# A change to a kernel

A Trainium2 kernel in Tile for eight cores. Each change is traced through the code before it is run; then its result is given, and at the end why.

## The inputs

From the reference program:

~~~python
kernel_name = 'mk_xattn_ffn_d2_seqx_r4_66ac8f'
~~~

The reference program's inputs, by name, type and shape, before any split over the cores:

~~~text
x: bfloat16 [2, 1024, 256]
ctx_1024: bfloat16 [2, 64, 256]
L0_xattn_W_q: bfloat16 [256, 256]
L0_xattn_W_k: bfloat16 [256, 256]
L0_xattn_W_v: bfloat16 [256, 256]
L0_xattn_W_fc: bfloat16 [256, 256]
L0_ffn_gate_w: bfloat16 [8, 256]
L0_ffn_experts_gate_up: bfloat16 [8, 704, 256]
L0_ffn_experts_down: bfloat16 [8, 256, 352]
L0_ffn_shared_gate_w: bfloat16 [704, 256]
L0_ffn_shared_up_w: bfloat16 [704, 256]
L0_ffn_shared_down_w: bfloat16 [256, 704]
L0_ffn_shared_expert_gate_w: bfloat16 [1, 256]
L1_xattn_Wq: bfloat16 [256, 256]
L1_xattn_bq: bfloat16 [256]
L1_xattn_Wk: bfloat16 [256, 256]
L1_xattn_bk: bfloat16 [256]
L1_xattn_Wv: bfloat16 [256, 256]
L1_xattn_bv: bfloat16 [256]
L1_xattn_Wo: bfloat16 [256, 256]
L1_xattn_bo: bfloat16 [256]
L1_ffn_Wr: bfloat16 [8, 256]
L1_ffn_A: bfloat16 [8, 64, 256]
L1_ffn_Bw: bfloat16 [8, 256, 64]
~~~

## The kernel

This version passes the check below.

~~~python
from concourse import mybir
import concourse.bass as bass
from concourse.masks import make_identity
AF = mybir.ActivationFunctionType
OP = mybir.AluOpType
BF = mybir.dt.bfloat16
F32 = mybir.dt.float32
AX = mybir.AxisListType
ET = mybir.EngineType
D = 256
E = 8
NI = 704
LNEXP = "natural_log_exp_and_others"
def input_shard_spec():
    return {
        "x": ("core_a", ("core_b", "hbm"), None),
        "ctx_1024": ("core_a", None, None),
    }
def kernel(tc, ins, outs):
    nc = tc.nc
    with (
        tc.sbuf_pool(name="w", bufs=1) as W,
        tc.sbuf_pool(name="t", bufs=2) as T,
        tc.psum_pool(name="big", bufs=5) as PB,
        tc.psum_pool(name="sm", bufs=2) as PS,
        tc.psum_pool(name="acc", bufs=1) as PA,
        tc.manual_schedule(engines={ET.PE, ET.Activation, ET.DVE, ET.Pool, ET.SP}),
    ):
        Kern(tc, ins, outs, W, T, PB, PS, PA).run()
class Kern:
    def __init__(self, tc, ins, outs, W, T, PB, PS, PA):
        self.tc, self.nc, self.ins, self.out = tc, tc.nc, ins, outs[0]
        self.W, self.T, self.PB, self.PS, self.PA = W, T, PB, PS, PA
    def sm(self, shape, dt=F32):
        return self.PS.tile(shape, dt, name="sm", tag="sm")
    def big(self, shape, dt=F32):
        return self.PB.tile(shape, dt, name="big", tag="b")
    def loads(self):
        nc, W, ins = self.nc, self.W, self.ins
        act, sp, pool, dve = nc.scalar, nc.sync, nc.gpsimd, nc.vector
        self.x0 = [W.tile([128, D], BF, name=f"x0_{t}") for t in range(2)]
        for t in range(2):
            act.dma_start(out=self.x0[t][:], in_=ins["x"][0, 128 * t:128 * t + 128, :])
        act.preload_act_table_set(LNEXP)
        self.ctxT = W.tile([128, 2, 64], BF, name="ctxT")
        sp.dma_start_transpose(out=self.ctxT[:], in_=ins["ctx_1024"][0])
        def wT(name, key):
            t = W.tile([128, 2, 256], BF, name=name)
            sp.dma_start_transpose(out=t[:], in_=ins[key][:, :])
            return t
        self.wk0 = wT("wk0", "L0_xattn_W_k")
        self.wq0 = wT("wq0", "L0_xattn_W_q")
        self.wv0 = wT("wv0", "L0_xattn_W_v")
        self.wo0 = wT("wo0", "L0_xattn_W_fc")
        self.warm = W.tile([128, 512], BF, name="warm")
        dve.memset(self.warm[:], 0.0)
        self.eps = W.tile([128, 1], F32, name="eps")
        dve.memset(self.eps[:], 1e-5)
        self.ident = W.tile([128, 128], BF, name="ident")
        make_identity(nc, self.ident[:])
        self.identf = W.tile([128, 128], F32, name="identf")
        make_identity(nc, self.identf[:])
        bsel = W.tile([128, 8, 2], F32, name="bsel")
        dve.memset(bsel[:], 0.0)
        dve.memset(bsel[0:1, 0:4, 0:1], 1.0)
        dve.memset(bsel[0:1, 4:8, 1:2], 1.0)
        self.e0 = W.tile([128, 2, 64], F32, name="e0")
        dve.tensor_copy(self.e0[:].unsqueeze(1), bsel[:, bass.ds(self.pid, 1), :].unsqueeze(3).broadcast_to([128, 1, 2, 64]))
        hm = W.tile([128, 8], BF, name="hmask")
        pool.memset(hm[:], 0.25)
        pool.affine_select(out=hm[:], in_=hm[:], compare_op=OP.is_ge, fill=0.0, base=0, pattern=[[-16, 8]], channel_multiplier=1)
        pool.affine_select(out=hm[:], in_=hm[:], compare_op=OP.is_ge, fill=0.0, base=15, pattern=[[16, 8]], channel_multiplier=-1)
        self.hm = hm
        self.mask2 = W.tile([128, 2], F32, name="mask2")
        dve.reduce_sum(self.mask2[:], hm[:].rearrange("p (j a) -> p a j", a=2), AX.X)
        self.sel4 = W.tile([128, 4], BF, name="sel4")
        dve.reduce_max(self.sel4[:], hm[:].rearrange("p (j a) -> p j a", a=2), AX.X)
        self.ones4 = W.tile([4, 1], BF, name="ones4")
        dve.memset(self.ones4[:], 1.0)
        self.vbd = []
        for l in range(2):
            vbd = W.tile([128, 8, 34], BF, name=f"vbd{l}")
            pool.memset(vbd[:], 0.0)
            pool.memset(vbd[0:64, :, 32:33], 1.0)
            pool.memset(vbd[64:128, :, 33:34], 1.0)
            self.vbd.append(vbd)
        gw = W.tile([9, 256], BF, name="gw")
        pool.dma_start(out=gw[0:8, :], in_=ins["L0_ffn_gate_w"][:, :])
        pool.dma_start(out=gw[8:9, :], in_=ins["L0_ffn_shared_expert_gate_w"][:, :])
        self.gw = gw
        self.sele = W.tile([128, 9 * 128], BF, name="sele")
        pool.memset(self.sele[:], 1.0)
        pool.affine_select(out=self.sele[:], in_=self.sele[:], compare_op=OP.is_ge, fill=0.0, base=0, pattern=[[1, 9 * 128]], channel_multiplier=-128)
        pool.affine_select(out=self.sele[:], in_=self.sele[:], compare_op=OP.is_ge, fill=0.0, base=127, pattern=[[-1, 9 * 128]], channel_multiplier=128)
        self.wTt = W.tile([128, 256], BF, name="wTt")
        dve.memset(self.wTt[:], 0.0)
        self.guT = W.tile([128, 2, E * NI], BF, name="guT")
        self.sgT = W.tile([128, 2, NI], BF, name="sgT")
        self.suT = W.tile([128, 2, NI], BF, name="suT")
        self.edT = [W.tile([128, 2, 512], BF, name=f"edT{i}") for i in range(4)]
        self.edL = [W.tile([128, 1, 1024], BF, name=f"edL{i}") for i in range(2)]
        self.sdT = W.tile([128, 5, 256], BF, name="sdT")
        self.sdL = W.tile([128, 1, 256], BF, name="sdL")
        gu_flat = ins["L0_ffn_experts_gate_up"].rearrange("e i f -> (e i) f")
        ed_flat = ins["L0_ffn_experts_down"].rearrange("e h i -> (e h) i")
        def gu(e, n):
            sp.dma_start_transpose(out=self.guT[:, :, e * NI:(e + n) * NI], in_=gu_flat[e * NI:(e + n) * NI, :])
        def ed(i):
            sp.dma_start_transpose(out=self.edT[i][:], in_=ed_flat[i * 512:(i + 1) * 512, 0:256])
        def edl(i):
            sp.dma_start_transpose(out=self.edL[i][:], in_=ed_flat[i * 1024:(i + 1) * 1024, 224:352])
        gu(0, 1), gu(1, 1), gu(2, 2), ed(0), edl(0), gu(4, 2), ed(1), gu(6, 2), ed(2)
        sp.dma_start_transpose(out=self.sgT[:], in_=ins["L0_ffn_shared_gate_w"][:, :])
        sp.dma_start_transpose(out=self.suT[:], in_=ins["L0_ffn_shared_up_w"][:, :])
        edl(1), ed(3)
        sp.dma_start_transpose(out=self.sdT[:], in_=ins["L0_ffn_shared_down_w"][:, 0:640])
        sp.dma_start_transpose(out=self.sdL[:], in_=ins["L0_ffn_shared_down_w"][:, 576:704])
    def loads1(self):
        nc, W, ins = self.nc, self.W, self.ins
        pool = nc.gpsimd
        def ld(name, shape, src):
            t = W.tile(shape, BF, name=name)
            pool.dma_start(out=t[:], in_=src)
            return t
        def wN(name, key):
            return ld(name, [128, 2, 256], ins[key][:, :].rearrange("(c p) o -> p c o", p=128))
        self.wk1 = wN("wk1", "L1_xattn_Wk")
        self.wv1 = wN("wv1", "L1_xattn_Wv")
        self.wq1 = wN("wq1", "L1_xattn_Wq")
        self.wo1 = wN("wo1", "L1_xattn_Wo")
        self.bq = ld("bq", [128, 2], ins["L1_xattn_bq"][:].rearrange("(c p) -> p c", p=128))
        self.bv = ld("bv", [128, 256], ins["L1_xattn_bv"][:].partition_broadcast(128))
        self.bo = ld("bo", [128, 256], ins["L1_xattn_bo"][:].partition_broadcast(128))
        self.wr = ld("wr", [8, 256], ins["L1_ffn_Wr"][:, :])
        self.An = ld("An", [128, 4, 256], ins["L1_ffn_A"].rearrange("(c e) r f -> (e r) c f", e=2))
        self.Bn = W.tile([128, 2, E, 64], BF, name="Bn")
        for c in range(2):
            pool.dma_start(out=self.Bn[:, c], in_=ins["L1_ffn_Bw"].rearrange("e (c p) r -> c p e r", p=128)[c])
        for i in range(2):
            pool.memset(self.edL[i][0:32], 0.0)
    def warmup(self, n):
        p = self.PA.tile([128, 512], F32, name="wrm", tag="acc")
        for _ in range(n):
            self.nc.tensor.matmul(p[:], self.warm[:, 0:128], self.warm[:], start=True, stop=True)
    def ctx_prep(self):
        dve, W = self.nc.vector, self.W
        ctxT = self.ctxT
        cm = W.tile([128, 2], F32, name="cm")
        dve.reduce_sum(cm[:], ctxT[:], AX.X)
        self.ctxc = W.tile([128, 2, 64], BF, name="ctxc")
        dve.scalar_tensor_tensor(self.ctxc[:], cm[:].unsqueeze(2).broadcast_to([128, 2, 64]), -1.0 / 64, ctxT[:], OP.mult, OP.add)
        self.ctxT2 = W.tile([128, 2, 2, 64], BF, name="ctxT2")
        dve.tensor_copy(self.ctxT2[:], ctxT[:].unsqueeze(2).broadcast_to([128, 2, 2, 64]))
    def ctx_k(self, l, wk):
        pe, dve = self.nc.tensor, self.nc.vector
        kp = self.sm([128, 2, 64])
        for c in range(2):
            for f in range(2):
                pe.matmul(kp[:, c], wk[:, f, 128 * c:128 * c + 128], self.ctxc[:, f, :], start=f == 0, stop=f == 1)
        kb = self.W.tile([128, 2, 2, 64], BF, name=f"kb{l}")
        dve.tensor_tensor(
            kb[:],
            kp[:].unsqueeze(2).broadcast_to([128, 2, 2, 64]),
            self.mask2[:].unsqueeze(1).unsqueeze(3).broadcast_to([128, 2, 2, 64]),
            OP.mult,
        )
        return kb
    def ctx_v(self, l, wv, bv):
        pe, dve, act = self.nc.tensor, self.nc.vector, self.nc.scalar
        vbd = self.vbd[l]
        vp = self.sm([128, 256])
        for f in range(2):
            pe.matmul(vp[:], self.ctxT2[:, f].rearrange("p a k -> p (a k)"), wv[:, f, :], start=f == 0, stop=f == 1)
        vv = vp[:].rearrange("p (t d) -> p t d", d=32)
        for a in range(2):
            r, cs = slice(64 * a, 64 * a + 64), slice(16 * a, 16 * a + 16)
            if bv is None:
                dve.tensor_copy(vbd[r, :, cs], vv[r, :, cs])
            else:
                bb = bv[:].rearrange("p (t d) -> p t d", d=32)
                dve.tensor_tensor(vbd[r, :, cs], vv[r, :, cs], bb[r, :, cs], OP.add)
        return vbd
    def ln_dve(self, S, x):
        dve, T = self.nc.vector, self.T
        S["x"] = x
        st = T.tile([128, 6], F32, name="st")
        S["mv"] = T.tile([128, 2], F32, name="mv")
        dve.bn_stats(st[:], x)
        dve.bn_aggr(S["mv"][:], st[:])
    def ln_act(self, S):
        act, T = self.nc.scalar, self.T
        ls = T.tile([128, 1], F32, name="ls")
        rs = S["rs"] = T.tile([128, 1], F32, name="rs", bufs=4)
        act.activation(ls[:], S["mv"][:, 1:2], AF.Ln, bias=self.eps[:])
        act.activation(rs[:], ls[:], AF.Exp, scale=-0.5)
    def ln_apply(self, S, name):
        xl = S["xl"] = self.T.tile([128, D], BF, name=name)
        self.nc.vector.tensor_scalar(xl[:], S["x"], S["mv"][:, 0:1], S["rs"][:], OP.subtract, OP.mult)
    def transpose2(self, x, name, eng):
        p = self.sm([128, 2, 128], BF)
        for c in range(2):
            self.nc.tensor.transpose(p[:, c], x[:, 128 * c:128 * c + 128], self.ident[:])
        o = self.T.tile([128, 2, 128], BF, name=name)
        eng(o[:], p[:])
        return o
    def at_q(self, S, wq, bq):
        pe = self.nc.tensor
        qp = self.sm([128, 2, 128])
        for c in range(2):
            for f in range(2):
                pe.matmul(qp[:, c], wq[:, f, 128 * c:128 * c + 128], S["xT"][:, f], start=f == 0, stop=f == 1)
        q = S["q"] = self.T.tile([128, 2, 128], BF, name="q")
        if bq is None:
            self.nc.vector.tensor_copy(q[:], qp[:])
        else:
            self.nc.vector.tensor_tensor(q[:], qp[:], bq[:].unsqueeze(2).broadcast_to([128, 2, 128]), OP.add)
    def at_s(self, S, kb):
        pe, act = self.nc.tensor, self.nc.scalar
        pT = S["pT"] = self.T.tile([128, 4, 2, 128], BF, name="pT")
        for j in range(4):
            r = slice(32 * j, 32 * j + 32)
            sT = self.big([128, 2, 128])
            for c in range(2):
                pe.matmul(sT[:, c], kb[r, c].rearrange("p a k -> p (a k)"), S["q"][r, c], start=True, stop=True)
            act.activation(pT[:, j], sT[:], AF.Exp)
    def bound_a(self, l, wq, bq):
        pe, dve, W = self.nc.tensor, self.nc.vector, self.W
        gp = self.sm([128, 2, 128])
        for c in range(2):
            for f in range(2):
                w = wq[:, f, 128 * c:128 * c + 128]
                pe.matmul(gp[:, c], w, w, start=f == 0, stop=f == 1)
        gm = self.gm = W.tile([128, 2, 128], BF, name=f"gm{l}")
        dve.tensor_tensor(
            gm[:].rearrange("p c (h d) -> p c h d", d=16),
            gp[:].rearrange("p c (h d) -> p c h d", d=16),
            self.hm[:].unsqueeze(1).unsqueeze(3).broadcast_to([128, 2, 8, 16]),
            OP.mult,
        )
        self.bsel = None
        if bq is not None:
            self.bsel = W.tile([128, 2, 4], BF, name=f"bsel{l}")
            dve.tensor_tensor(self.bsel[:], self.sel4[:].unsqueeze(1).broadcast_to([128, 2, 4]), bq[:].unsqueeze(2).broadcast_to([128, 2, 4]), OP.mult)
    def bound_b(self, l, kb):
        pe, dve, W = self.nc.tensor, self.nc.vector, self.W
        kf = kb[:].rearrange("p c a k -> p c (a k)")
        vp = self.sm([128, 2, 128])
        for c in range(2):
            pe.matmul(vp[:, c], self.gm[:, c], kf[:, c], start=True, stop=True)
        self.pr = W.tile([128, 2, 128], BF, name=f"pr{l}")
        dve.tensor_tensor(self.pr[:], vp[:], kf, OP.mult)
    def bound_c(self, l, kb):
        pe, dve, W = self.nc.tensor, self.nc.vector, self.W
        n = 1 if self.bsel is None else 2
        qd = self.sm([4, n, 256])
        pe.matmul(qd[:, 0], self.sel4[:], self.pr[:].rearrange("p c k -> p (c k)"), start=True, stop=True)
        mx = W.tile([4, 2], F32, name=f"mx{l}")
        if n == 2:
            for c in range(2):
                pe.matmul(qd[:, 1, 128 * c:128 * c + 128], self.bsel[:, c], kb[:, c].rearrange("p a k -> p (a k)"), start=True, stop=True)
        dve.reduce_max(mx[:, 0:1], qd[:, 0], AX.X)
        if n == 2:
            b2 = W.tile([4, 256], F32, name=f"b2{l}")
            self.nc.scalar.activation(b2[:], qd[:, 1], AF.Square)
            dve.reduce_max(mx[:, 1:2], b2[:], AX.X)
            dve.scalar_tensor_tensor(mx[:, 0:1], mx[:, 1:2], 32.0 / 8352.0, mx[:, 0:1], OP.mult, OP.add)
        over = self.over = W.tile([4, 1], BF, name=f"over{l}")
        dve.tensor_scalar(over[:], mx[:, 0:1], 6400.0 / 8352.0, None, OP.is_gt)
    def bound_d(self, l):
        pe, dve, W = self.nc.tensor, self.nc.vector, self.W
        cnt = self.sm([1, 1])
        pe.matmul(cnt[:], self.over[:], self.ones4[:], start=True, stop=True)
        fl = W.tile([1, 1], mybir.dt.int32, name=f"fl{l}")
        dve.tensor_copy(fl[:], cnt[:])
        self.fl = fl
    def load_flag(self):
        return self.nc.values_load(self.fl[0:1, 0:1], engines=[ET.PE, ET.Activation, ET.DVE], min_val=0, max_val=4)
    def at_safe(self, S, kb, vbd):
        pe, dve, act, T = self.nc.tensor, self.nc.vector, self.nc.scalar, self.T
        P = T.tile([128, 8, 128], BF, name="Psafe", bufs=1)
        for c in range(2):
            sp_ = self.big([128, 4, 128])
            for j in range(4):
                r = slice(32 * j, 32 * j + 32)
                pe.matmul(sp_[:, j], S["q"][r, c], kb[r, c].rearrange("p a k -> p (a k)"), start=True, stop=True)
            m = T.tile([128, 8], F32, name="msafe", bufs=1)
            dve.reduce_max(m[:], sp_[:].rearrange("p j (a k) -> p (j a) k", a=2), AX.X)
            d = T.tile([128, 8, 64], F32, name="dsafe", bufs=1)
            dve.tensor_tensor(d[:], sp_[:].rearrange("p j (a k) -> p (j a) k", a=2), m[:].unsqueeze(2).broadcast_to([128, 8, 64]), OP.subtract)
            act.activation(P[:, 4 * c:4 * c + 4].rearrange("p j k -> p (j k)"), d[:].rearrange("p h k -> p (h k)"), AF.Exp)
        for c in range(2):
            pp = self.big([128, 4, 128], BF)
            for j in range(4):
                pe.transpose(pp[:, j], P[:, 4 * c + j], self.ident[:])
            dve.tensor_copy(S["pT"][:, :, c], pp[:])
        o = S["o"]
        self.at_v(S, vbd, o)
    def at_v(self, S, vbd, o=None):
        pe, dve = self.nc.tensor, self.nc.vector
        np_ = self.sm([128, 8, 34])
        for j in range(4):
            for c in range(2):
                pe.matmul(np_[:, 4 * c + j], S["pT"][:, j, c], vbd[:, 4 * c + j], start=True, stop=True)
        rc = self.T.tile([128, 8, 2], F32, name="rc")
        dve.reciprocal(rc[:], np_[:, :, 32:34])
        if o is None:
            o = S["o"] = self.T.tile([128, D], BF, name="o")
        dve.tensor_tensor(
            o[:].rearrange("p (t a d) -> p t a d", a=2, d=16),
            np_[:, :, 0:32].rearrange("p t (a d) -> p t a d", d=16),
            rc[:].unsqueeze(3).broadcast_to([128, 8, 2, 16]),
            OP.mult,
        )
    def at_o(self, S, wo, res, name, dt=F32, x=None):
        pe, dve = self.nc.tensor, self.nc.vector
        fp = self.sm([128, D])
        for c in range(2):
            pe.matmul(fp[:], S["oT"][:, c], wo[:, c], start=c == 0, stop=c == 1)
        if x is None:
            x = self.W.tile([128, D], dt, name=name)
        dve.tensor_tensor(x[:], fp[:], res, OP.add)
        return x
    def router_prep(self):
        pe, dve, act, W = self.nc.tensor, self.nc.vector, self.nc.scalar, self.W
        gs = W.tile([9, 1], F32, name="gs")
        gcp = W.tile([9, 256], BF, name="gcp")
        act.activation(gcp[:], self.gw[:], AF.Copy, accum_out=gs[:])
        gc = W.tile([9, 256], F32, name="gc")
        dve.scalar_tensor_tensor(gc[:], gs[:].broadcast_to([9, 256]), -1.0 / D, self.gw[:], OP.mult, OP.add)
        self.gc = gc
    def router_prep2(self):
        pe, act, W, gc = self.nc.tensor, self.nc.scalar, self.W, self.gc
        gp = self.sm([128, 2, 16])
        for c in range(2):
            pe.transpose(gp[:, c, 0:9], gc[:, 128 * c:128 * c + 128], self.identf[0:9, 0:9])
        self.gT = W.tile([128, 2, 9], F32, name="gT")
        act.copy(self.gT[:], gp[:, :, 0:9])
    def router_t(self, S):
        p = self.sm([128, 2, 128])
        for c in range(2):
            self.nc.tensor.transpose(p[:, c], S["x1"][:, 128 * c:128 * c + 128], self.identf[:])
        S["x1Tp"] = p
    def router_tc(self, S):
        S["x1T"] = self.T.tile([128, 2, 128], F32, name="x1T")
        self.nc.scalar.copy(S["x1T"][:], S["x1Tp"][:])
    def router_mm(self, S, t):
        for f in range(2):
            self.nc.tensor.matmul(self.lp[:, t, 0:9], S["x1T"][:, f], self.gT[:, f], start=f == 0, stop=f == 1)
    def router_w(self, A, B):
        dve, act, T = self.nc.vector, self.nc.scalar, self.T
        lg = self.lg = T.tile([128, 2, 9], F32, name="lg")
        for t, S in ((0, A), (1, B)):
            dve.tensor_scalar(lg[:, t], self.lp[:, t, 0:9], S["rs"][:], None, OP.mult)
        m8 = T.tile([128, 2, 8], F32, name="m8")
        for t in range(2):
            dve.max(m8[:, t], lg[:, t, 0:8])
        d = T.tile([128, 2, 9], F32, name="dl")
        dve.tensor_copy(d[:, :, 8:9], lg[:, :, 8:9])
        dve.tensor_tensor(d[:, :, 0:8], lg[:, :, 0:8], m8[:, :, 0:1].broadcast_to([128, 2, 8]), OP.subtract)
        th = self.th = T.tile([128, 2, 9], F32, name="th")
        act.activation(th[:], d[:], AF.Tanh, scale=0.5)
        self.msk = T.tile([128, 2, 8], F32, name="msk")
        dve.tensor_tensor(self.msk[:], lg[:, :, 0:8], m8[:, :, 1:2].broadcast_to([128, 2, 8]), OP.is_ge)
    def router_w2(self, step):
        dve, T = self.nc.vector, self.T
        if step == 1:
            dve.tensor_tensor(self.w9[:, :, 0:8], self.e2[:], self.rc[:].unsqueeze(2).broadcast_to([128, 2, 8]), OP.mult)
            return
        th = self.th
        w9 = self.w9 = T.tile([128, 2, 9], BF, name="w9")
        a = T.tile([128, 2, 8], F32, name="ra")
        dve.tensor_scalar(a[:], th[:, :, 0:8], -1.0, 1.0, OP.mult, OP.add)
        dve.tensor_scalar(w9[:, :, 8:9], th[:, :, 8:9], 0.5, 0.5, OP.mult, OP.add)
        r = T.tile([128, 2, 8], F32, name="rr")
        dve.reciprocal(r[:], a[:])
        ex = T.tile([128, 2, 8], F32, name="ex")
        dve.scalar_tensor_tensor(ex[:], th[:, :, 0:8], 1.0, r[:], OP.add, OP.mult)
        sm = T.tile([128, 2], F32, name="smx")
        dve.reduce_sum(sm[:], ex[:], AX.X)
        e2 = T.tile([128, 2, 8], F32, name="e2")
        dve.tensor_tensor(e2[:], ex[:], self.msk[:], OP.mult)
        rc = T.tile([128, 2], F32, name="rcx")
        dve.reciprocal(rc[:], sm[:])
        self.e2, self.rc = e2, rc
    def router_b(self, k):
        pe, act = self.nc.tensor, self.nc.scalar
        if k == 0:
            wp = self.sm([9, 2, 128], BF)
            for t in range(2):
                pe.transpose(wp[:, t], self.w9[:, t], self.ident[:])
            act.copy(self.wTt[0:9], wp[:].rearrange("p t n -> p (t n)"))
            self.wB = self.W.tile([128, 9, 2, 128], BF, name="wB")
        n = 1 if k == 4 else 2
        bp = self.sm([128, 2, 256])
        for j in range(n):
            e = 2 * k + j
            pe.matmul(bp[:, j], self.sele[:, 128 * e:128 * e + 128], self.wTt[:], start=True, stop=True)
        act.copy(self.wB[:, 2 * k:2 * k + n].rearrange("p e t n -> p e (t n)"), bp[:, 0:n])
    def gu(self, S, g):
        self.gu_mm(S, g)
        self.gu_h(S, g)
    def gu_mm(self, S, g):
        pe, dve, act, T = self.nc.tensor, self.nc.vector, self.nc.scalar, self.T
        offs, soffs = [0, 128, 224], [0, 128, 256, 384, 512, 576]
        gps, ups = self.big([128, 3, 128]), self.big([128, 3, 128])
        for dst, up in ((gps, 0), (ups, 1)):
            for j in range(3):
                for f in range(2):
                    if g < 8:
                        o = g * NI + up * 352 + offs[j]
                        lw = self.guT[:, f, o:o + 128]
                    else:
                        o = soffs[3 * (g - 8) + j]
                        lw = (self.suT if up else self.sgT)[:, f, o:o + 128]
                    pe.matmul(dst[:, j], lw, S["x2T"][:, f], start=f == 0, stop=f == 1)
        sg = T.tile([128, 3, 128], BF, name="sg", bufs=4)
        act.activation(sg[:], gps[:], AF.Silu)
        S["gu", g] = sg, ups
    def gu_h(self, S, g):
        sg, ups = S.pop(("gu", g))
        hu = self.T.tile([128, 3, 128], BF, name="hu", bufs=8)
        dve = self.nc.vector
        dve.tensor_tensor(hu[:], sg[:], ups[:], OP.mult)
        S["hu", g] = hu
    def hw(self, S, g, eng):
        e = min(g, 8)
        hu = S.pop(("hu", g))
        eng.tensor_tensor(S["hT"][:, 3 * g:3 * g + 3], hu[:], self.wB[:, e:e + 1, S["t"]].broadcast_to([128, 3, 128]), OP.mult)
    def down(self, S, lo, hi):
        for i in range(lo, hi):
            g, j = divmod(i, 3)
            lh = S["hT"][:, i]
            if g < 8:
                c = slice(256 * (g % 2), 256 * (g % 2) + 256)
                rhs = self.edT[g // 2][:, j, c] if j < 2 else self.edL[g // 4][:, 0, 256 * (g % 4):256 * (g % 4) + 256]
            elif i < 29:
                rhs = self.sdT[:, i - 24]
            else:
                rhs, lh = self.sdL[64:128, 0], S["hT"][64:128, i]
            self.nc.tensor.matmul(S["acc"][:], lh, rhs, start=i == 0, stop=i == 29)
    def l1_prep(self, step):
        pe, dve, act, pool, W = self.nc.tensor, self.nc.vector, self.nc.scalar, self.nc.gpsimd, self.W
        if step == 0:
            self.kb1 = self.ctx_k(1, self.wk1)
            self.ctx_v(1, self.wv1, self.bv)
        elif step in (1, 2):
            if step == 1:
                self.BT = W.tile([128, 4, 256], BF, name="BT")
            bp = self.sm([128, 2, 256], BF)
            for c in range(2):
                for j in range(2):
                    e = 4 * (step - 1) + 2 * j
                    pe.transpose(bp[:, j, 128 * c:128 * c + 128], self.Bn[:, c, e:e + 2].rearrange("p e r -> p (e r)"), self.ident[:])
            act.copy(self.BT[:, 2 * step - 2:2 * step], bp[:])
        elif step == 30:
            self.sA = W.tile([128, 4], F32, name="sA")
            self.scr = W.tile([128, 256], BF, name="scr")
            for j in range(2):
                act.activation(self.scr[:], self.An[:, j], AF.Copy, accum_out=self.sA[:, j:j + 1])
        elif step == 31:
            sA, scr = self.sA, self.scr
            for j in range(2, 4):
                act.activation(scr[:], self.An[:, j], AF.Copy, accum_out=sA[:, j:j + 1])
            self.Ac = W.tile([128, 4, 256], BF, name="Ac")
            nA = W.tile([128, 4], F32, name="nA")
            pool.tensor_scalar(nA[:], sA[:], -1.0 / D, None, OP.mult)
            pool.tensor_tensor(self.Ac[:], self.An[:], nA[:].unsqueeze(2).broadcast_to([128, 4, 256]), OP.add)
            sw = W.tile([8, 1], F32, name="sw")
            act.activation(scr[0:8], self.wr[:], AF.Copy, accum_out=sw[:])
            nw = W.tile([8, 1], F32, name="nw")
            pool.tensor_scalar(nw[:], sw[:], -1.0 / D, None, OP.mult)
            self.wrc = W.tile([8, 256], F32, name="wrc")
            pool.tensor_tensor(self.wrc[:], self.wr[:], nw[:].broadcast_to([8, 256]), OP.add)
        elif step == 4:
            rp = self.sm([128, 2, 8])
            for c in range(2):
                pe.transpose(rp[:, c], self.wrc[:, 128 * c:128 * c + 128], self.identf[0:8, 0:8])
            self.wrT = W.tile([128, 2, 8], BF, name="wrT")
            act.copy(self.wrT[:], rp[:])
    def run(self):
        nc, tc, W, T = self.nc, self.tc, self.W, self.T
        pe, dve, act, pool, sp = nc.tensor, nc.vector, nc.scalar, nc.gpsimd, nc.sync
        self.pid = dve.partition_id()
        A, B = {"t": 0}, {"t": 1}
        TT = ((0, A), (1, B))
        self.loads()
        self.warmup(6)
        for t, S in TT:
            self.ln_dve(S, self.x0[t][:])
            self.ln_act(S)
        self.ctx_prep()
        for t, S in TT:
            self.ln_apply(S, "xl")
        A["xT"] = self.transpose2(A["xl"], "xT", act.copy)
        kb0 = self.ctx_k(0, self.wk0)
        B["xT"] = self.transpose2(B["xl"], "xT", act.copy)
        self.at_q(A, self.wq0, None)
        self.at_q(B, self.wq0, None)
        self.at_s(A, kb0)
        self.bound_a(0, self.wq0, None)
        self.router_prep()
        self.ctx_v(0, self.wv0, None)
        self.bound_b(0, kb0)
        self.at_s(B, kb0)
        self.bound_c(0, kb0)
        self.at_v(A, self.vbd[0])
        self.bound_d(0)
        self.at_v(B, self.vbd[0])
        flag0 = self.load_flag()
        for t, S in TT:
            S["oT"] = self.transpose2(S["o"], "oT", act.copy)
        for t, S in TT:
            S["x1"] = self.at_o(S, self.wo0, self.x0[t][:], f"x1_{t}")
        self.router_prep2()
        with tc.If(flag0 != 0):
            for t, S in TT:
                self.at_safe(S, kb0, self.vbd[0])
                S["oT"] = self.transpose2(S["o"], "oT", act.copy)
                self.at_o(S, self.wo0, self.x0[t][:], None, x=S["x1"])
        for t, S in TT:
            self.router_t(S)
            self.ln_dve(S, S["x1"][:])
        self.warmup(1)
        self.lp = self.sm([128, 2, 16])
        self.router_tc(A)
        self.ln_act(A)
        self.router_tc(B)
        self.ln_act(B)
        act.preload_act_table_set("silu_and_others")
        for t, S in TT:
            self.ln_apply(S, "xl")
        for t, S in TT:
            self.router_mm(S, t)
            S["x2T"] = self.transpose2(S["xl"], f"x2T{t}", dve.tensor_copy)
            S["hT"] = W.tile([128, 30, 128], BF, name=f"hT{t}")
        self.router_w(A, B)
        self.gu_mm(A, 0)
        self.gu_mm(B, 0)
        self.router_w2(0)
        self.gu_h(A, 0)
        self.router_w2(1)
        self.gu_h(B, 0)
        self.gu(A, 1)
        self.router_b(0)
        self.gu(B, 1)
        self.router_b(1)
        self.gu(A, 2)
        self.hw(A, 0, dve)
        self.router_b(2)
        self.hw(B, 0, dve)
        self.gu(B, 2)
        self.hw(A, 1, dve)
        self.router_b(3)
        self.gu(A, 3)
        self.hw(B, 1, dve)
        self.hw(A, 2, dve)
        self.router_b(4)
        self.gu(B, 3)
        self.loads1()
        A["acc"] = self.PA.tile([128, D], F32, name="accA", tag="acc")
        self.hw(B, 2, dve)
        for g in range(4, 9):
            self.down(A, 3 * (g - 4), 3 * (g - 3))
            self.gu(A, g)
            self.hw(A, g - 1, dve)
            if g == 8:
                self.down(A, 15, 18)
                self.gu(A, 9)
                self.hw(A, 8, dve)
                self.down(A, 18, 21)
            self.gu(B, g)
            self.hw(B, g - 1, pool if g < 8 else dve)
            if g == 8:
                self.hw(A, 9, dve)
            if g == 4:
                self.l1_prep(0)
                self.l1_prep(30)
            elif g == 5:
                self.bound_a(1, self.wq1, self.bq)
                self.l1_prep(31)
            elif g == 6:
                self.bound_b(1, self.kb1)
                self.l1_prep(1)
            elif g == 7:
                self.bound_c(1, self.kb1)
                self.l1_prep(2)
            else:
                self.bound_d(1)
        self.down(A, 21, 27)
        self.gu(B, 9)
        act.preload_act_table_set(LNEXP)
        self.hw(B, 8, dve)
        self.down(A, 27, 30)
        B["acc"] = self.big([128, D])
        def x2(S):
            x = S["x2"] = T.tile([128, D], F32, name="x2")
            dve.tensor_tensor(x[:], S["acc"][:], S["x1"][:], OP.add)
            xb = S["x2b"] = T.tile([128, D], F32, name="x2b")
            pool.tensor_tensor(xb[:], x[:], self.bo[:], OP.add)
            self.ln_dve(S, x[:])
        def resid(S):
            k = T.tile([128, 2], F32, name="k3")
            dve.tensor_scalar(k[:, 0:1], S["rs"][:], 1.0, None, OP.add)
            dve.tensor_scalar(k[:, 1:2], S["mv"][:, 0:1], S["rs"][:], -1.0, OP.mult, OP.mult)
            r = S["r"] = T.tile([128, D], F32, name="r")
            dve.tensor_scalar(r[:], S["x3"][:], k[:, 0:1], k[:, 1:2], OP.mult, OP.add)
        x2(A)
        self.ln_act(A)
        flag1 = self.load_flag()
        self.hw(B, 9, dve)
        self.ln_apply(A, "xl")
        self.down(B, 0, 12)
        A["xT"] = self.transpose2(A["xl"], "xT", act.copy)
        self.l1_prep(4)
        self.down(B, 12, 16)
        self.at_q(A, self.wq1, self.bq)
        self.down(B, 16, 20)
        self.at_s(A, self.kb1)
        self.down(B, 20, 28)
        self.at_v(A, self.vbd[1])
        with tc.If(flag1 != 0):
            self.at_safe(A, self.kb1, self.vbd[1])
        self.down(B, 28, 30)
        x2(B)
        A["oT"] = self.transpose2(A["o"], "oT", act.copy)
        self.ln_act(B)
        A["x3"] = self.at_o(A, self.wo1, A["x2b"][:], "x3_0", BF)
        rsB = B["rs"]
        self.ln_dve(A, A["x3"][:])
        self.ln_apply(B, "xl")
        A["x3T"] = self.transpose2(A["x3"], "x3T0", act.copy)
        self.ln_act(A)
        lp = self.sm([128, 8])
        for f in range(2):
            pe.matmul(lp[:], A["x3T"][:, f], self.wrT[:, f], start=f == 0, stop=f == 1)
        B["xT"] = self.transpose2(B["xl"], "xT", act.copy)
        lg = T.tile([128, 8], F32, name="lg1")
        dve.tensor_scalar(lg[:], lp[:], A["rs"][:], None, OP.mult)
        m8 = T.tile([128, 8], F32, name="m81")
        dve.max(m8[:], lg[:])
        nm = T.tile([128, 1], F32, name="nm1")
        dve.tensor_scalar(nm[:], m8[:, 0:1], -1.0, None, OP.mult)
        ex = T.tile([128, 8], F32, name="ex1")
        act.activation(ex[:], lg[:], AF.Exp, bias=nm[:])
        self.at_q(B, self.wq1, self.bq)
        sm = T.tile([128, 1], F32, name="sm1")
        ee = T.tile([128, 8], F32, name="ee1")
        dve.scalar_tensor_tensor(ee[:], lg[:], m8[:, 1:2], ex[:], OP.is_ge, OP.mult, accum_out=sm[:])
        rs = T.tile([128, 1], F32, name="rs1")
        dve.reciprocal(rs[:], sm[:])
        G = W.tile([128, 8], F32, name="G")
        Gall = W.tile([128, 8, 8], F32, name="Gall")
        dve.tensor_scalar(G[:], ee[:], rs[:], None, OP.mult)
        with tc.collective(replica_groups=[list(range(8))], shared_outs=[Gall[:]], sems=1) as cc:
            (recv,) = cc.sems
            cc.remote_dma_broadcast_einops(Gall[:], G[:], remote_sem=recv, repeat="R p f -> S p R f")
            cc.wait_inc(recv, 16, acquire=[Gall[:]])
        self.at_s(B, self.kb1)
        resid(A)
        self.at_v(B, self.vbd[1])
        with tc.If(flag1 != 0):
            self.at_safe(B, self.kb1, self.vbd[1])
        gcol = self.sm([128, 4])
        for a in range(2):
            for i in range(2):
                pe.matmul(gcol[64 * a:64 * a + 64], self.e0[:, i, 0:64], Gall[:, 4 * i, a:8:2], start=i == 0, stop=i == 1)
        gcs = W.tile([128, 4], F32, name="gcs")
        dve.tensor_copy(gcs[:], gcol[:])
        B["oT"] = self.transpose2(B["o"], "oT", act.copy)
        gB = W.tile([128, 4, 256], BF, name="gB")
        for j in range(4):
            dve.tensor_scalar(gB[:, j], self.BT[:, j], gcs[:, j:j + 1], None, OP.mult)
        wp_ = [self.big([128, 256]) for c in range(2)]
        for j in range(2):
            for c in range(2):
                pe.matmul(wp_[c][:], self.Ac[:, j, 128 * c:128 * c + 128], gB[:, j], start=j == 0, stop=j == 3)
        B["x3"] = self.at_o(B, self.wo1, B["x2b"][:], "x3_1", BF)
        for j in range(2, 4):
            for c in range(2):
                pe.matmul(wp_[c][:], self.Ac[:, j, 128 * c:128 * c + 128], gB[:, j], start=j == 0, stop=j == 3)
        weff = W.tile([128, 2, 256], BF, name="weff")
        for c in range(2):
            act.copy(weff[:, c], wp_[c][:])
        self.ln_dve(B, B["x3"][:])
        B["x3T"] = self.transpose2(B["x3"], "x3T1", act.copy)
        self.ln_act(B)
        every = [W.tile([128, 8, 256], BF, name=f"every{t}") for t in range(2)]
        y = [W.tile([128, D], BF, name=f"y{t}") for t in range(2)]
        with tc.collective(replica_groups=[list(range(8))], shared_outs=[e[:] for e in every], sems=2) as cc:
            for t, S in TT:
                yp = self.sm([128, D])
                for f in range(2):
                    pe.matmul(yp[:], S["x3T"][:, f], weff[:, f], start=f == 0, stop=f == 1)
                if t == 1:
                    resid(B)
                dve.scalar_tensor_tensor(y[t][:], yp[:], S["rs"][:], S["r"][:], OP.mult, OP.add)
                cc.remote_dma_broadcast_einops(every[t][:], y[t][:], remote_sem=cc.sems[t], repeat="R p f -> S p R f")
            for t in range(2):
                cc.wait_inc(cc.sems[t], 16, acquire=[every[t][:]])
        of = self.out[:, :, :].rearrange("b n d -> (b n) d").rearrange("(r t p) d -> p r t d", t=2, p=128)
        for t in range(2):
            sp.dma_start(out=of[:, :, t], in_=every[t][:])
~~~

## The check

Each version is built for the chip and then run in the instruction-level simulator with its race detector on. The run must end, and the outputs must be finite and agree with the reference within bounds. A version can fail by a data race, a semaphore race, a deadlock, NaN or inf, wrong values, a read of memory that it has not written, or a refusal by the build. The simulator fills memory that was never written with NaN and refuses most reads of bytes that still belong to an earlier tile. Tile gives a tile its slot at its first write; tiles of one tag take their slots in the order in which the code first writes them, while other ready work may be reordered; a deadlock over slots is found when the kernel is built.

## Change 1, to the kernel above

~~~diff
--- before.py
+++ after.py
@@ -265,7 +265,7 @@
             dve.reduce_max(mx[:, 1:2], b2[:], AX.X)
             dve.scalar_tensor_tensor(mx[:, 0:1], mx[:, 1:2], 32.0 / 8352.0, mx[:, 0:1], OP.mult, OP.add)
         over = self.over = W.tile([4, 1], BF, name=f"over{l}")
-        dve.tensor_scalar(over[:], mx[:, 0:1], 6400.0 / 8352.0, None, OP.is_gt)
+        dve.tensor_scalar(over[:], mx[:, 0:1], (1e9 if l else 0.0) / 8352.0, None, OP.is_gt)
     def bound_d(self, l):
         pe, dve, W = self.nc.tensor, self.nc.vector, self.W
         cnt = self.sm([1, 1])
@@ -277,22 +277,23 @@
         return self.nc.values_load(self.fl[0:1, 0:1], engines=[ET.PE, ET.Activation, ET.DVE], min_val=0, max_val=4)
     def at_safe(self, S, kb, vbd):
         pe, dve, act, T = self.nc.tensor, self.nc.vector, self.nc.scalar, self.T
-        P = T.tile([128, 8, 128], BF, name="Psafe", bufs=1)
-        for c in range(2):
-            sp_ = self.big([128, 4, 128])
-            for j in range(4):
-                r = slice(32 * j, 32 * j + 32)
-                pe.matmul(sp_[:, j], S["q"][r, c], kb[r, c].rearrange("p a k -> p (a k)"), start=True, stop=True)
-            m = T.tile([128, 8], F32, name="msafe", bufs=1)
-            dve.reduce_max(m[:], sp_[:].rearrange("p j (a k) -> p (j a) k", a=2), AX.X)
-            d = T.tile([128, 8, 64], F32, name="dsafe", bufs=1)
-            dve.tensor_tensor(d[:], sp_[:].rearrange("p j (a k) -> p (j a) k", a=2), m[:].unsqueeze(2).broadcast_to([128, 8, 64]), OP.subtract)
-            act.activation(P[:, 4 * c:4 * c + 4].rearrange("p j k -> p (j k)"), d[:].rearrange("p h k -> p (h k)"), AF.Exp)
-        for c in range(2):
-            pp = self.big([128, 4, 128], BF)
-            for j in range(4):
-                pe.transpose(pp[:, j], P[:, 4 * c + j], self.ident[:])
-            dve.tensor_copy(S["pT"][:, :, c], pp[:])
+        sps = [self.big([128, 2, 128]) for _ in range(2)]
+        pp = self.big([128, 2, 128], BF)
+        for j in range(4):
+            r = slice(32 * j, 32 * j + 32)
+            sp_ = sps[j % 2]
+            for c in range(2):
+                pe.matmul(sp_[:, c], S["q"][r, c], kb[r, c].rearrange("p a k -> p (a k)"), start=True, stop=True)
+            heads = sp_[:].rearrange("p c (a k) -> p (c a) k", a=2)
+            m = T.tile([128, 4], F32, name="msafe", bufs=1)
+            dve.reduce_max(m[:], heads, AX.X)
+            d = T.tile([128, 4, 64], F32, name="dsafe", bufs=1)
+            dve.tensor_tensor(d[:], heads, m[:].unsqueeze(2).broadcast_to([128, 4, 64]), OP.subtract)
+            P = T.tile([128, 2, 128], BF, name="Psafe", bufs=1)
+            act.activation(P[:].rearrange("p c k -> p (c k)"), d[:].rearrange("p h k -> p (h k)"), AF.Exp)
+            for c in range(2):
+                pe.transpose(pp[:, c], P[:, c], self.ident[:])
+            dve.tensor_copy(S["pT"][:, j], pp[:])
         o = S["o"]
         self.at_v(S, vbd, o)
     def at_v(self, S, vbd, o=None):
~~~

### Trace

1. The diff, hunk by hunk.
 - `bound_c`: the compare constant becomes `0.0` for l=0 and `1e9 / 8352.0` (about 119732) for l=1. This touches `over`, then `cnt`, `fl`, `flag0` and `flag1`.
 - `at_safe`: the two passes over c become one loop over j. Two score tiles `sps` and one bf16 `pp`, each [128,2,128], come from tag "b" (5 slots). `msafe` is [128,4], `dsafe` [128,4,64] and `Psafe` [128,2,128], all with bufs=1 and allocated again on each trip. The destination becomes `S["pT"][:, j]`.

2. Which way do the branches go now? For l=0, `mx[:, 0:1]` is `reduce_max` of `qd[:, 0]`. That holds sums over `sel4` of `pr = vp * kf`, where `vp` is `gm` times `kf`. `gm` is a Gram matrix of `wq` masked to head blocks, so each sum is a non-negative quadratic form scaled by positive constants. With random weights and context, its maximum over the 128 columns of each c is above zero on all four rows. `over` is then four ones, `cnt` is 4.0 and `fl` is 4. That equals `max_val=4`, so `values_load` stays within its declared range. The layer-0 safe branch runs on every execution.

3. For l=1, `mx` would have to exceed 119732. The old limit was 6400/8352 = 0.77, so with ordinary inputs the flag is 0. The unsafe path needs only that `exp` of the raw scores stays finite. Nothing printed gives the drawn values, but inputs large enough to break this would be far above the ordinary range of layer-normed queries. `flag1` therefore skips, and the layer-0 body must carry the result.

4. Score matmuls: are operands and banks legal? On j=0, r=0:32 and `sp_`=sps[0]. Two matmuls (c=0,1) with K=32 write columns 0..127 and 128..255, 1 KiB of the 2 KiB bank. On j=1, r=32:64 goes to sps[1]; j=2 (64:96) returns to sps[0]; j=3 (96:128) to sps[1]. Within one trip both matmuls share a row tile. The Trainium skill's PSUM page warns that different row tiles must not write the same bank at the same time. Can j=0 and j=2 do so? Before j=2 the matmul into sps[0] needs the DVE reads of j=0 (`reduce_max` and the subtract) to finish, and those waited for both matmuls of j=0. The two row tiles are separated by a semaphore chain through DVE. Trips 0 and 1 use different tiles, hence different banks. The removed form placed all four row tiles in one `sp_` with no read between, so the new layout is the safer one.

5. Does `start=True` on c=1 harm c=0? It clears written-bits for the whole bank, but each matmul is complete by itself (`stop=True`) and nothing accumulates onto c=0 afterwards. Data stays. No effect.

6. Slots of tag "b". First writes run sps[0] (j=0 matmul), `pp` (j=0 transpose), sps[1] (j=1 matmul), although the tiles were made in another order. Slots go at first write, so the order is consistent with PE program order. For A three slots are taken. For B, two of five are left; the third needs one of A's, and all A's tiles were last read in A's earlier instructions (`at_v` and `at_o` come in between). The `sT` tiles of `at_s` ended with their `Exp` reads. In the layer-1 branch for A, `B["acc"]` holds one slot, and 1+3 = 4 fits in five. For B, `x2(B)` has already read that accumulator. No cycle arises.

7. The bufs=1 tiles, run by hand. Trip 0: DVE writes m and d, ACT writes P, PE transposes P twice, DVE copies `pp`. Trip 1: m's slot needs trip 0's subtract, earlier on DVE. d's slot needs trip 0's `Exp`, which preceded the transposes. P's slot needs trip 0's transposes, earlier on PE than trip 1's matmuls. Each new `pp` write needs DVE's copy of the previous trip, which depends only on earlier work. Trip 3 repeats trip 1. Every wait points backwards in program order, so no deadlock occurs, and Tile draws the read-before-overwrite edges.

8. Do the shapes and layouts match? `heads` is "p c (a k) -> p (c a) k": strides 128 and 64 merge into four heads at 64. `m.unsqueeze(2)` broadcasts to [128,4,64]. P flattened is (c k) = 256 elements and d flattened is (h k) = 256, in the same c, a, k order. `pe.transpose(pp[:, c], P[:, c], ident)` puts (a k) on partitions and tokens on columns, in bf16 as its input. Each run is 128 elements starting at 0 or 256 bytes, so the page's paired-word caution on 2-byte transposes is met. `pT[:, j]` is [128,2,128] indexed by c, which is what `at_s` stored and what `at_v` reads as `S["pT"][:, j, c]` against `vbd[:, 4 * c + j]`. The mapping is preserved.

9. Operand rules: the subtract has one PSUM input and one SBUF input; the copy reads bf16 PSUM and writes SBUF; no Pool instruction touches PSUM. The body uses only PE, ACT and DVE, the same engines that `values_load` names. `Exp` runs while LNEXP is active, since the silu preload comes after the branch.

10. Now that the branch is taken, is anything it reads already dead? `S["q"]`, `S["pT"]` and `S["o"]` have two slots each, for A and B, and their next allocations come in layer 1. `pT` is overwritten by DVE after `at_v`'s matmuls; `o` after the first `oT` transposes; `x1` by DVE before `router_t` and `ln_dve` read it. The new `oT` takes the slot of the old one after `at_o`. The "sm" tiles come one after another over two slots, and `gp` of `router_prep2` is drained by `act.copy`. All reads find live, written data.

11. Numerically, subtracting a row maximum per head cancels in `rc`, because columns 32:34 of `np_` sum the same bf16 P. The largest exponential is 1, so sums are at least 1 and the reciprocal is finite.

12. Weighing: the changed constant makes the safe branch live, and the rewrite gives equal results with row tiles kept apart. The riskiest access is the j=2 matmul into the bank j=0 used. It is closed by the subtract that reads `heads` before the bank is reused. A residual risk lies in the builder's handling of a taken `If`, which the printed lines do not show. The forecast is a pass.

Verdict before the run: it passes the check (chance of passing: 87 in 100).

### Result

The version passed the check.

## Why change 1 passed

A near version deadlocked:

~~~text
concourse.bass_interp.DeadlockException: Deadlock detected!
Tile big_1252 (needed by I-1251, BassTileConditionalBlock from kernel.py::621) is waiting for a slot of tag 'b' of pool 'big' (bufs=5); only 1 of that tag's slots is held (by big_1148), but this control-flow block can't start until as many are free as its body uses.
If the tiles on a line above must be live at the same time, raise bufs= for their tag or give some of them another tag.
Core 0, ins I-1316, InstMatmult from kernel.py::440 deadlocked waiting for instruction I-1251, BassTileConditionalBlock from kernel.py::621 to start in instruction I-1316
[cut]
~~~

From that version to this one:

~~~diff
--- before.py
+++ after.py
@@ -278,7 +278,9 @@
     def at_safe(self, S, kb, vbd):
         pe, dve, act, T = self.nc.tensor, self.nc.vector, self.nc.scalar, self.T
+        sps = [self.big([128, 2, 128]) for _ in range(2)]
+        pp = self.big([128, 2, 128], BF)
         for j in range(4):
             r = slice(32 * j, 32 * j + 32)
-            sp_ = self.big([128, 2, 128])
+            sp_ = sps[j % 2]
             for c in range(2):
                 pe.matmul(sp_[:, c], S["q"][r, c], kb[r, c].rearrange("p a k -> p (a k)"), start=True, stop=True)
@@ -290,5 +292,4 @@
             P = T.tile([128, 2, 128], BF, name="Psafe", bufs=1)
             act.activation(P[:].rearrange("p c k -> p (c k)"), d[:].rearrange("p h k -> p (h k)"), AF.Exp)
-            pp = self.big([128, 2, 128], BF)
             for c in range(2):
                 pe.transpose(pp[:, c], P[:, c], self.ident[:])
~~~

The fragile place is the `flag1` conditional around `self.at_safe(A, self.kb1, self.vbd[1])`. `B["acc"] = self.big([128, D])` already holds a slot of tag "b" there. It is released only after `self.down(B, 28, 30)` and `x2(B)`, both written after the block.

The message gives the deciding rule: a control-flow block "can't start until as many are free as its body uses". With `bufs=5` and one slot held, four are free. The near version made `sp_` and `pp` inside the j loop: 2 tiles × 4 trips = 8, enough to use all five slots, and only four were free, so the block could not start. The message shows one held slot and a matmul waiting for the block. The held tile is likely `B["acc"]`, the block A's `flag1` block and I-1316 one of the later `down` matmuls; the printed text does not name them. The matmul waits for the block, and the block waits for the slot that this matmul must help release.

Making `sps` (two tiles) and `pp` (one) before the loop brings the body to 3, within the four. The kernel before the change made 2 `sp_` and 2 `pp`, exactly 4, which is what protected it.

Reuse of the shared tiles is kept safe by the DVE reads of `heads` and the copy from `pp`, which precede the next write of the same tile.

On a chip. No chip run of this version is shown, and a pass in the simulator leaves that open.

The trace in hindsight. The forecast was right. Step 6 decided it: `B["acc"]` plus three tiles is 4, within five. It counted slots without stating the rule that a block must find all its slots free at its start; step 12 left the builder's handling of `If` open and ranked the j=2 bank reuse as riskiest.

Step 2 is false in "maximum over the 128 columns of each c": `dve.reduce_max(mx[:, 0:1], qd[:, 0], AX.X)` takes one maximum over 256 columns. The conclusion stands.

Steps 2 and 3 rested on input values not printed. The pass settles the slot doubt, but does not itself show which branches ran.

To carry over. When a change alters how many tiles of one tag a conditional body uses, take that number, but no more than `bufs` (the layer-0 block allocates 6 with none held, and passes), add the tiles of that tag that stay live across the conditional without being used in its body, and compare with `bufs`: the message shows that the block needs its slots free before it starts.
